# A change to a kernel

A Trainium2 kernel in Tile. Each change is traced through the code before it is run; then its result is given, and at the end why.

## The inputs

From the reference program:

~~~python
kernel_name = 'mk_decoder_postln_d4_seqx_r8_d5ea24'
~~~

The reference program's inputs, by name, type and shape:

~~~text
x: float32 [32, 64, 128]
ctx_1024: float32 [32, 64, 128]
mask_1x1xSxS2_bk0: bool [1, 1, 64, 64]
mask_Bx1x1xS2_ik0: int32 [32, 1, 1, 64]
mask_1x1xSxS2_ik0: int32 [1, 1, 64, 64]
L0_attn_wq: float32 [128, 128]
L0_attn_bq: float32 [128]
L0_attn_wk: float32 [128, 128]
L0_attn_bk: float32 [128]
L0_attn_wv: float32 [128, 128]
L0_attn_bv: float32 [128]
L0_attn_wo: float32 [128, 128]
L0_attn_bo: float32 [128]
L0_xattn_Wq_c: float32 [128, 128]
L0_xattn_bq_c: float32 [128]
L0_xattn_Wk_s: float32 [128, 128]
L0_xattn_bk_s: float32 [128]
L0_xattn_Wv_s: float32 [128, 128]
L0_xattn_bv_s: float32 [128]
L0_xattn_Wq_s: float32 [128, 128]
L0_xattn_bq_s: float32 [128]
L0_xattn_Wk_c: float32 [128, 128]
L0_xattn_bk_c: float32 [128]
L0_xattn_Wv_c: float32 [128, 128]
L0_xattn_bv_c: float32 [128]
L0_xattn_Wg: float32 [128, 256]
L0_xattn_bg: float32 [128]
L0_ffn_wqkv: float32 [2, 128, 1536]
L0_ffn_q_scale: float32 [2, 64]
L0_ffn_k_scale: float32 [2, 64]
L0_ffn_wo: float32 [2, 512, 128]
L0_ffn_ln_g: float32 [2, 128]
L0_ffn_ln_b: float32 [2, 128]
L0_ffn_w1: float32 [2, 128, 682]
L0_ffn_b1: float32 [2, 682]
L0_ffn_w2: float32 [2, 341, 128]
L0_ffn_b2: float32 [2, 128]
L1_attn_wq: float32 [1024, 128]
L1_attn_w_kv_down: float32 [64, 128]
L1_attn_w_k_up: float32 [1024, 64]
L1_attn_w_v_up: float32 [1024, 64]
L1_attn_wo: float32 [128, 1024]
L1_xattn_Wq: float32 [128, 128]
L1_xattn_Wk: float32 [128, 128]
L1_xattn_Wv: float32 [128, 128]
L1_xattn_Wo: float32 [128, 128]
L1_xattn_bo: float32 [128]
L1_ffn_Wr: float32 [8, 128]
L1_ffn_br: float32 [8]
L1_ffn_W1: float32 [8, 512, 128]
L1_ffn_b1: float32 [8, 512]
L1_ffn_W2: float32 [8, 128, 512]
L1_ffn_b2: float32 [8, 128]
L2_attn_Wq: float32 [128, 128]
L2_attn_bq: float32 [128]
L2_attn_Wk: float32 [128, 128]
L2_attn_bk: float32 [128]
L2_attn_Wv: float32 [128, 128]
L2_attn_bv: float32 [128]
L2_attn_Wo: float32 [128, 128]
L2_attn_bo: float32 [128]
L2_xattn_Wq: float32 [128, 128]
L2_xattn_bq: float32 [128]
L2_xattn_Wk: float32 [128, 128]
L2_xattn_bk: float32 [128]
L2_xattn_Wv: float32 [128, 128]
L2_xattn_bv: float32 [128]
L2_xattn_Wo: float32 [128, 128]
L2_xattn_bo: float32 [128]
L2_ffn_gate_w: float32 [128, 8]
L2_ffn_gate_b: float32 [8]
L2_ffn_w1: float32 [8, 128, 512]
L2_ffn_b1: float32 [8, 512]
L2_ffn_w2: float32 [8, 512, 128]
L2_ffn_b2: float32 [8, 128]
L3_attn_Wq: float32 [128, 128]
L3_attn_bq: float32 [128]
L3_attn_Wk: float32 [128, 128]
L3_attn_bk: float32 [128]
L3_attn_Wv: float32 [128, 128]
L3_attn_bv: float32 [128]
L3_attn_Wo: float32 [128, 128]
L3_attn_bo: float32 [128]
L3_attn_token_positions: int32 [256]
L3_xattn_Wq: float32 [128, 128]
L3_xattn_bq: float32 [128]
L3_xattn_Wk: float32 [128, 128]
L3_xattn_bk: float32 [128]
L3_xattn_Wv: float32 [128, 128]
L3_xattn_bv: float32 [128]
L3_ffn_kernel: bfloat16 [128, 128]
L3_ffn_input_scale: float32 [1]
L3_ffn_kernel_scale: float32 [1]
L3_ffn_bias: bfloat16 [128]
~~~

## The kernel

This version passes the check below. Parts that the changes do not touch are left out, as marked.

~~~python
import math
from contextlib import ExitStack
import ml_dtypes
import numpy as np
import concourse.bass as bass
import concourse.tile as tile
from concourse import mybir
from concourse._compat import with_exitstack
F32 = mybir.dt.float32
BF16 = mybir.dt.bfloat16
I32 = mybir.dt.int32
U8 = mybir.dt.uint8
U32 = mybir.dt.uint32
# ... lines 14 to 16 left out
P = 128
B, S, D = 32, 64, 128
NT = B * S
NBLK = 4
TB = NT // NBLK
BPB = B // NBLK
TPB = TB // P
CAP = 80
NEXP = 8
NTT = NT // P
NTL = NTT + NEXP - 1
XR = D + 4
SORTED = NEXP * NT + NEXP * P - P
# ... lines 30 to 34 left out
def _constants():
# ... lines 36 to 53 left out
    pos = np.arange(S, dtype=f)
# ... lines 55 to 59 left out
    for name, th in (("r0", th0), ("r3", th3)):
        th = th.astype(f)[:, (p % 8) // 2].T
        cos, sin = np.cos(th), np.sin(th) * sgn8
        s8 = f(1.0 / math.sqrt(8))
# ... lines 64 to 72 left out
    half = np.arange(0, 64, 2, dtype=f)
    base = (half + f(0.4 * 64)) / f(1.4 * 64)
# ... lines 75 to 94 left out
        self.rows, self.n, self.at, self.pieces = rows, 0, {}, []
# ... lines 96 to 98 left out
        self.at[name] = (self.n, a.shape[1], a.shape[0])
# ... lines 100 to 106 left out
def _packs(i):
# ... lines 108 to 115 left out
    first = ("ident", "ident2", "causal", "head4", "r0")
# ... lines 117 to 120 left out
    def attn8(name, pre, names, rope=False, bias=True, out=True):
        wq, wk, wv, wo = (np.asarray(i[pre + n]) for n in names[:3] + (names[3] if out else names[2],))
        pc = dict(wq=wq.T, wk=wk.T, wv=wv.T)
        if out:
            pc["wo"] = wo.T
        if bias:
            bq, bk, bv = (np.asarray(i[pre + n]) for n in names[4:6] + ("bv",))
            pc.update(bq=col(bq), bk=col(bk), bv=col(bv))
        if rope:
            pc.update(wqs=wq[swap].T, wks=wk[swap].T, bqs=col(bq[swap]), bks=col(bk[swap]))
        pack(name, **pc)
# ... lines 132 to 170 left out
    row = lambda v: np.asarray(v).reshape(1, -1)
# ... lines 172 to 187 left out
    at = {n: pk.at for n, pk in packs.items()}
# ... lines 189 to 214 left out
def bc(ap, axis, n):
    ap = ap.unsqueeze(axis)
    shape = list(ap.shape)
    shape[axis] = n
    return ap.to_broadcast(shape)
# ... lines 220 to 222 left out
    def at(self, step, place, f):
        self.work.setdefault((step, place), []).append(f)
# ... lines 225 to 228 left out
class Decoder:
    def __init__(self, ctx, tc, ins, at, out):
        self.tc, self.nc, self.ins, self.at, self.out = tc, tc.nc, ins, at, out
# ... lines 232 to 239 left out
    def ps8(self, tag, name):
        n = 1024 if tag == "S" else 512
        return self.psum.tile([P, n], F32, tag=tag, name=name, bufs=self.BUFS8[tag])
    def sb(self, shape, tag, bufs, dt=F32):
        return self.work.tile(shape, dt, tag=tag, name=tag, bufs=bufs)
    def q2(self, shape, name, dt=F32):
        return self.work.tile(shape, dt, tag="q2", name=name, bufs=self.NQ[0])
    def q4(self, shape, name, dt=F32):
        return self.work.tile(shape, dt, tag="q4", name=name, bufs=self.NQ[1])
    def const(self, shape, name, dt=F32, bufs=1):
        return self.keep.tile(shape, dt, tag=name, name=name, bufs=bufs)
    def once(self, shape, name, dt=F32):
        return self.sb(shape, name, 1, dt)
    def load(self, tile_, src):
        self.nc.sync.dma_start(tile_, src)
    ROTATING = dict(
# ... lines 256 to 258 left out
    def load_pack(self, name):
        n = self.ins[name].shape[1]
        tag, bufs = self.ROTATING.get(name, ("w_" + name, 1))
# ... lines 262 to 265 left out
        src = self.ins[name]
        if src.shape[0] == 1:
            src = src[0].partition_broadcast(P)
        self.load(t[:, :n], src)
        return {k: t[:r if r > 1 else P, o : o + w] for k, (o, w, r) in self.at[name].items()}
    def mm(self, out, lhsT, rhs, start=True, stop=True):
        self.nc.tensor.matmul(out, lhsT=lhsT, rhs=rhs, start=start, stop=stop)
    def tt(self, out, a, b, op, eng=None):
        (eng or self.nc.vector).tensor_tensor(out=out, in0=a, in1=b, op=op)
    def setup(self):
# ... lines 276 to 278 left out
        self.xt, self.xT, self.xfull = [], [], [None] * NBLK
        w = {}
        w["l0a"] = self.load_pack("l0a")
        for b in range(NBLK):
            xT = self.const([P, TB], "xT", bufs=5)
# ... lines 284 to 305 left out
        self.ident = self.c["ident"]
# ... lines 307 to 309 left out
        nc.vector.tensor_copy(self.identb, self.c["ident"])
        self.causal = self.const([P, 64], "causal", BF16)
        nc.vector.tensor_copy(self.causal, self.c["causal"])
        self.ones = self.const([P, P], "ones")
        nc.gpsimd.memset(self.ones, 1.0)
        self.tokens = self.const([P, NTT], "tokens", I32)
# ... lines 316 to 328 left out
    def clear(self, sp, first):
        self.cleared = []
        zero = {}
        def start():
            z = zero[0] = self.q2([P, 3, XR], "zero")
            self.nc.gpsimd.memset(z, 0.0)
            self.nc.gpsimd.memset(z.bitcast(I32)[:, :, D:], 1 << 16)
        def part(dst, o, n, m, d):
# ... lines 337 to 340 left out
        parts = [(self.sorted_x, i * P * 15, 5, 3, XR) for i in range(9)]
# ... lines 342 to 344 left out
    def rstd(self, var, n):
        nc = self.nc
        r = self.sb([P, TPB], "rstd", 4)
        nc.gpsimd.tensor_scalar(r[:, :n], var, EPS, None, ALU.add)
        self.tt(r[:, :n], r[:, :n], self.nhalf[:, :n], ALU.pow, nc.gpsimd)
        return r
    def layernorm(self, z, last=False):
        nc = self.nc
        st = self.sb([P, TPB, 6], "bnst", 3)
        mv = self.sb([P, TPB, 2], "bnmv", 3)
# ... lines 355 to 366 left out
    def transposed(self, x):
        ps = self.ps("M", "xTps")
        for t in range(TPB):
            self.nc.tensor.transpose(ps[:, t * P : (t + 1) * P], x[:, t, :], self.ident)
        xT = self.const([P, TB], "xT", bufs=5)
        self.nc.scalar.copy(xT, ps)
        return xT
    def residual(self, x, row):
# ... lines 375 to 413 stand in the diff
        got = {}
        def proj(wname, x):
            ps = self.ps8("G", "proj")
            self.mm(ps, w[wname], x)
            return ps
        def turned(wname, bname, x, tab, o):
            ps, ps2 = proj(wname, x), proj(wname + "s", x)
            t1 = self.q2([P, TB], "rot")
            nc.vector.scalar_tensor_tensor(v3(o), v3(ps), w[bname], bc(tab[:, 0:64], 1, BPB), ALU.add, ALU.mult)
# ... lines 423 to 429 stand in the diff
                turned("wq", "bq", self.xT[blk], rope[:, 0:128], qT)
            elif "bq" in w:
                nc.scalar.activation(qT, proj("wq", self.xT[blk]), AF.Identity, bias=bqs, scale=scale)
            else:
                nc.scalar.mul(qT, proj("wq", self.xT[blk]), scale)
        def k_part():
            kT = self.q2([P, TB], "k8")
            if rope is not None:
                turned("wk", "bk", src(blk), rope[:, 128:256], kT)
            elif "bk" in w:
                nc.scalar.activation(kT, proj("wk", src(blk)), AF.Identity, bias=w["bk"], scale=1.0)
            else:
                nc.scalar.copy(kT, proj("wk", src(blk)))
# ... lines 443 to 449 stand in the diff
            p3 = self.ps8("G", "vps").rearrange("p (b h d) -> p b h d", h=8, d=8)
            wv = w["wv"].rearrange("p (h u d) -> p h u d", u=2, d=8)
            for b in range(BPB):
                for u in range(2):
                    self.mm(p3[64 * u : 64 * u + 64, b], x[:, b * S : (b + 1) * S], wv[:, :, u, :])
            v = got["v"] = self.v8[blk % 2]
# ... lines 456 to 462 stand in the diff
        ps = self.ps8("S", "s8")
        kind, m = mask[0], mask[0] and getattr(self, mask[1])
        for h in range(2):
            o = ps[:, h * 512 : (h + 1) * 512]
            o4 = o.rearrange("p (n h k) -> p n h k", n=2, k=S)
            g = 2 * gg + h
            if kind == "all":
                self.mm(o.rearrange("p (h k) -> p h k", k=S), self.identb, bc(m, 1, 8), True, False)
            elif kind == "batch":
# ... lines 472 to 487 left out
        mx = self.sb([P, 16], "mx8", 4)
# ... lines 489 to 493 left out
    def attn8_turn(self, pr):
        flat = pr.rearrange("p h k -> p (h k)")
        out = []
        for h in range(2):
            ps = self.ps8("G", "ptps").rearrange("p (n q) -> p n q", q=P)
            for j in range(4):
                c = (4 * h + j) * P
                self.nc.tensor.transpose(ps[:, j, :], flat[:, c : c + P], self.ident)
            o = self.q2([P, 4, P], "pT")
# ... lines 503 to 510 stand in the diff
            w = setup["w"] = self.w[name]
            setup["row"] = row
            if has_out and "bv" in w:
                ps = self.ps8("G", "bvps")
                self.mm(ps[:, 0:D], w["bv"].to_broadcast([P, P]), w["wo"])
                setup["row"] = self.sb([P, D], "borow", 2)
                self.tt(setup["row"], ps[:, 0:D], row, ALU.add)
            if rope is None and "bq" in w:
                setup["bqs"] = self.sb([P, 1], "bqs", 2)
# ... lines 520 to 526 stand in the diff
            blk, pp = divmod(m, 2)
            prs[n] = self.attn8_scores(blk, pp, gg, prep[blk][0], mask)
        def turn(n):
            pTs[n] = self.attn8_turn(prs.pop(n))
        def values(n):
            m, gg = divmod(n, 2)
            blk, pp = divmod(m, 2)
            if gg == 0:
                os_[m] = self.ps8("G", "o8")
# ... lines 536 to 550 left out
        def normal(m):
# ... lines 552 to 554 left out
            a = self.sb([P, 2, D], "a256", 3)
            self.tt(a.rearrange("p n (h d) -> p n h d", d=8), o3[:, :, :, 0:8], bc(rec, 3, 8), ALU.mult)
            os_[m] = a
        def turn_a(m):
            ps = self.ps8("G", "aT")
            a = os_.pop(m)
            for i in range(2):
                nc.tensor.transpose(ps[:, i * P : (i + 1) * P], a[:, i, :], self.ident)
# ... lines 563 to 572 stand in the diff
                ps = self.ps8("G", "y8")
                aT = os_.pop(m)
                for j in range(2):
# ... lines 576 to 589 stand in the diff
            sp.at(base + n + 2, 5, lambda n=n: values(n))
        for m in range(2 * NBLK):
# ... lines 592 to 597 stand in the diff
        st, cols = [{} for _ in range(NBLK)], {}
        def start():
            w = self.w[name]
            for n, b, f in (("hbg", "bg", 0.5), ("bqc", "bqc", s), ("bqs", "bqs", s)):
                cols[n] = self.once([P, 1], "c_" + n)
                nc.vector.tensor_scalar(cols[n], w[b], f, None, ALU.mult)
        def project(blk):
            w = self.w[name]
            xT, cT = self.xT[blk], self.ctxT[blk]
# ... lines 607 to 614 left out
        def values(blk):
            w = self.w[name]
            xT, cT = self.xT[blk], self.ctxT[blk]
# ... lines 618 to 625 left out
        def score(blk):
# ... lines 627 to 635 left out
            mx = self.sb([P, 8], "mx8", 4)
# ... lines 637 to 640 left out
            sm = self.sb([P, 8], "rec", 3)
# ... lines 642 to 657 left out
        def gate(blk):
# ... lines 659 to 677 left out
        for blk in range(NBLK):
# ... lines 679 to 684 left out
    def rope64(self, ps, cos, sin):
        s = ps.rearrange("p (c h d) -> p c h d", c=2, d=64)
        t1 = self.q4([P, 2, 8, 64], "turn")
# ... lines 688 to 699 left out
    def scores64(self, qT, kT, nh):
        nc = self.nc
        ps = self.ps8("S", "s64")
# ... lines 703 to 713 left out
        mx = self.sb([P, 2, nh], "mx8", 4)
# ... lines 715 to 720 left out
    def normal64(self, p3, nh):
        nc = self.nc
        sm = self.sb([P, 2 * nh], "rec", 3)
# ... lines 724 to 752 left out
    def tiles64(self, sp, first, n, project, twist, turn, nh, wo, done):
        st = {}
        ys = {}
        def start(i):
            st[i] = project(i)
        def rope(i):
# ... lines 759 to 790 left out
    def local_transformer(self, sp, base, names):
        nc = self.nc
        cur, tabs = {}, []
        def tables():
# ... lines 795 to 799 left out
        def shifted(l, blk):
            if l == 0:
                src, cur[l, blk] = self.xT[blk], self.xt[blk]
            else:
                src = self.ps8("G", "hps")
# ... lines 805 to 835 left out
        def twist(i, t):
            ps, rn = t
            tab = tabs[i // 16]
            full = lambda a: a.unsqueeze(2).to_broadcast([P, 2, 8, 64])
            t1 = self.rope64(ps, full(tab[:, :, 0, :]), full(tab[:, :, 1, :]))
# ... lines 841 to 849 left out
        def done(i, y):
# ... lines 851 to 856 left out
        def normed(l, blk):
# ... lines 858 to 863 left out
            st = self.sb([P, TPB, 6], "bnst", 3)
            mv = self.sb([P, TPB, 2], "bnmv", 3)
# ... lines 866 to 895 left out
        def second(l, blk):
            w, hs = self.w[names[l]], ff.pop((l, blk))
            x1 = x1s.pop((l, blk))
            xb = self.residual(x1, self.rows[f"l0f_b2{l}"])
# ... lines 900 to 920 left out
    def latent_attn(self, sp, base, name):
        nc = self.nc
        tab = self.c["r1"].rearrange("p (c s d) -> p c s d", c=2, d=64)
        lats, zs = {}, {}
# ... lines 925 to 929 left out
        def project(i):
            w = self.w[name]
            blk, t = divmod(i, TPB)
            xT, lat = self.xT[blk], lats[blk]
            tok = slice(t * P, (t + 1) * P)
            full = lambda a: a.unsqueeze(1).unsqueeze(1).to_broadcast([P, 2, 8, 64])
# ... lines 936 to 964 left out
        def done(i, y):
            blk, t = divmod(i, TPB)
            if t == 1:
                zs[blk] = self.q2([P, TPB, D], "z")
            r = slice(t - 1, t + 1)
            self.tt(zs[blk][:, r, :], y, self.xt[blk][:, r, :], ALU.add)
            if t == TPB - 1:
                self.norm(blk, zs.pop(blk), pool=False)
        self.tiles64(sp, base, 16, project, lambda i, t: t, turn, 8, lambda i: self.w[name]["wo"], done)
        for blk in range(NBLK):
            sp.at(base + 4 * blk - 1, 7, lambda blk=blk: latent(blk))
# ... lines 976 to 1022 stand in the diff
        ).ins
        for d in done:
            self.tc.declare_no_dep(i, d, reason="rows of different tokens")
        self.after(i, behind)
        done.append(i)
    def after(self, ins, done):
        dep = mybir.DependencyInfo(mybir.DependencyClass.Sync, mybir.DependencyReason.DATA)
        for d in done:
# ... lines 1031 to 1071 stand in the diff
        AHEAD = 3
        def fetch():
            big = self.big.rearrange("p (e n) -> p e n", e=NEXP)
# ... lines 1075 to 1082 stand in the diff
            whole = self.once([P, 8], "whole", I32)
            self.tt(whole, ps[:, 0:8], self.c["less1"], ALU.subtract)
            nc.vector.tensor_scalar(whole, whole, 7, 7, ALU.logical_shift_right, ALU.logical_shift_left)
            size = self.once([P, 8], "size")
            nc.vector.tensor_copy(size, whole)
            ends = [self.once([P, 8], f"ends{i}") for i in range(2)]
            cur = size
            for i, n in enumerate((1, 2, 4)):
# ... lines 1091 to 1101 left out
            rows = self.once([P, NTL], "tile_rows")
# ... lines 1103 to 1107 left out
            for j in range(NTL):
                if j % 3 == 0:
                    xg[j // 3] = self.q2([P, 3, XR], "xsorted")
                row = number(1, j, SORTED - P, mybir.EngineType.SP)
# ... lines 1112 to 1114 left out
        def number(i, j, most, engine):
# ... lines 1116 to 1119 left out
        def weights(j):
# ... lines 1121 to 1127 left out
        def turn(j):
            ps = self.ps8("G", "xsT")
            nc.tensor.transpose(ps[:, 0:P], xg[j // 3][:, j % 3, 0:D], self.ident)
            xT = self.sb([P, P], "xsT", 3)
# ... lines 1132 to 1146 left out
        def second(j):
# ... lines 1148 to 1158 left out
        def tile_(j):
            if j == 0:
                turn(0)
                turn(1)
            if j + 2 < NTL:
                turn(j + 2)
            hidden(j)
            if j:
# ... lines 1167 to 1176 stand in the diff
        self.routed(
# ... lines 1178 to 1191 stand in the diff
        NS = NEXP * CAP
        wts = [self.big[:, e * EROW : (e + 1) * EROW] for e in range(NEXP)]
        def fetch():
            for e, w in enumerate(wts):
# ... lines 1196 to 1208 stand in the diff
                n = min(3, NEXP - g)
                xg[g // 3] = self.q2([P, 3, XR], "chosen")
                self.load_after(xg[g // 3][0:CAP, 0:n, :], v[:, g : g + n, :], k["done"])
        def turn(e):
            ps = self.ps8("G", "xsT")
            nc.tensor.transpose(ps[:, 0:CAP], xg[e // 3][0:CAP, e % 3, 0:D], self.ident[0:CAP, 0:CAP])
            st[e] = self.sb([P, P], "xsT", 3)[:, 0:CAP]
            nc.scalar.copy(st[e], ps[:, 0:CAP])
# ... lines 1217 to 1224 left out
        def second(e):
# ... lines 1226 to 1235 left out
        def tile_(e):
            if e == 0:
                turn(0)
                turn(1)
            if e + 2 < NEXP:
                turn(e + 2)
            hidden(e)
            if e:
# ... lines 1244 to 1253 stand in the diff
                nc.vector.scalar_tensor_tensor(
                    z[b][:, t, :], z[b][:, t, :], k["gate"][:, n : n + 1], self.xt[b][:, t, :], ALU.mult, ALU.add
                )
            self.norm(b, z.pop(b), False if b else "both")
        self.routed(
# ... lines 1259 to 1268 stand in the diff
    def masks(self):
        nc = self.nc
        m8 = self.q2([P, S], "m1_u8", U8)
        for r in range(2):
            self.load(m8[64 * r : 64 * r + 64, :], self.ins["m1"])
        self.mask1 = self.const([P, S], "mask1", BF16)
        nc.vector.tensor_scalar(self.mask1, m8, 0.0, MASKED, ALU.is_equal, ALU.mult)
        s32 = self.q2([P, S], "m3s_i32", I32)
# ... lines 1277 to 1284 left out
        self.mask3 = self.const([P, B // 2, S], "mask3", BF16)
        nc.vector.tensor_scalar(self.mask3, p32, 0.0, MASKED, ALU.is_equal, ALU.mult)
        self.tt(self.mask3, self.mask3, bc(sub, 1, B // 2), ALU.min)
    def high(self, dst, v):
        self.nc.vector.tensor_scalar(dst.bitcast(I32), v.bitcast(I32), -4096, None, ALU.bitwise_and)
    def scale_parts(self, s):
        nc = self.nc
        p = self.sb([P, 4], "sparts", 2)
        nc.vector.reciprocal(p[:, 0:1], s)
        nc.vector.tensor_scalar(p[:, 1:2], p[:, 0:1], -1.0, None, ALU.mult)
# ... lines 1295 to 1325 stand in the diff
            k["sc"] = self.once([P, 1], "fscale")
# ... lines 1327 to 1354 stand in the diff
    k.setup()
    rows = k.rows
    x, c = (lambda b: k.xT[b]), (lambda b: k.ctxT[b])
    s8 = 1.0 / math.sqrt(8)
    late = lambda sp, step, name: sp.at(step, 0, lambda: k.w.update({name: k.load_pack(name)}))
    sp = Steps()
    sp.at(18, 7, k.masks)
    k.clear(sp, 34)
    k.attn8(sp, 0, "l0a", rope=k.c["r0"], row=rows["l0a_bo"], mask=("all", "causal"))
    k.gated_xattn(sp, 14, "l0x")
    late(sp, 14, "l2x")
    n = 14 + 9
    k.local_transformer(sp, n, ("l0f0", "l0f1"))
    late(sp, n + 9, "l0f1")
# ... lines 1369 to 1395 stand in the diff
        tc.manual_schedule(engines={mybir.EngineType.PE}),
    ):
        sp.run()
def kernel(**inputs):
    import concourse.bacc as bacc
    from concourse.bass_utils import run_bass_kernel_spmd
    arrays, at = _host(inputs)
    nc = bacc.Bacc("TRN2", target_bir_lowering=False, num_devices=1)
    ins = {
# ... lines 1405 to 1412 left out
~~~

## The check

Each version is built for the chip and then run in the instruction-level simulator with its race detector on. The run must end, and the outputs must be finite and agree with the reference within bounds. A version can fail by a data race, a semaphore race, a deadlock, NaN or inf, wrong values, a read of memory that it has not written, or a refusal by the build. The simulator fills memory that was never written with NaN and refuses most reads of bytes that still belong to an earlier tile. Tile gives a tile its slot at its first write; tiles of one tag take their slots in the order in which the code first writes them, while other ready work may be reordered; a deadlock over slots is found when the kernel is built.

## Change 1, to the kernel above

~~~diff
--- before.py
+++ after.py
@@ -375,39 +375,46 @@
         r = self.q2([P, TPB, D], "resid")
         self.tt(r, x, bc(row, 1, TPB), ALU.add, self.nc.gpsimd)
         return r
-    def norm(self, blk, z, pool=True, number=False):
-        nc = self.nc
+    def norm(self, blk, z, pool=True, number=False, part=(0, TPB)):
+        nc = self.nc
+        t0, n = part
         st = self.sb([P, TPB, 6], "bnst", 3)
         mv = self.sb([P, TPB, 2], "bnmv", 3)
-        for t in range(TPB):
-            nc.vector.bn_stats(st[:, t, :], z[:, t, :])
+        for t in range(n):
+            nc.vector.bn_stats(st[:, t, :], z[:, t0 + t, :])
             nc.vector.bn_aggr(mv[:, t, :], st[:, t, :])
-        r = self.rstd(mv[:, :, 1], TPB)
-        full = self.const([P, TPB, XR], "x", bufs=5)
-        x = full[:, :, 0:D]
-        if number:
-            nc.gpsimd.tensor_copy(full.bitcast(I32)[:, :, D:], bc(self.tokens[:, blk * TPB : (blk + 1) * TPB], 2, XR - D))
-        half = TPB // 2 if pool == "both" else 0
+        r = self.rstd(mv[:, 0:n, 1], n)
+        if t0 == 0:
+            full = self.xfull[blk] = self.const([P, TPB, XR], "x", bufs=5)
+            self.xt[blk], self.xT[blk] = full[:, :, 0:D], None
+            if number:
+                nc.gpsimd.tensor_copy(
+                    full.bitcast(I32)[:, :, D:], bc(self.tokens[:, blk * TPB : (blk + 1) * TPB], 2, XR - D)
+                )
+        x = self.xt[blk]
+        half = n // 2 if pool == "both" else 0
         if half or pool is None or pool:
             eng = nc.gpsimd if pool and not half else nc.vector
-            for t in range(half, TPB):
+            for t in range(half, n):
                 eng.tensor_scalar(
-                    x[:, t, :], z[:, t, :], mv[:, t, 0:1], r[:, t : t + 1], ALU.subtract, ALU.mult
+                    x[:, t0 + t, :], z[:, t0 + t, :], mv[:, t, 0:1], r[:, t : t + 1], ALU.subtract, ALU.mult
                 )
         if half or pool is False:
             nb = self.sb([P, TPB], "nb", 3)
-            nc.vector.scalar_tensor_tensor(nb, mv[:, :, 0], -1.0, r[:, 0:TPB], ALU.mult, ALU.mult)
-            for t in range(half or TPB):
-                nc.scalar.activation(x[:, t, :], z[:, t, :], AF.Identity, bias=nb[:, t : t + 1], scale=r[:, t : t + 1])
-        self.xt[blk], self.xT[blk], self.xfull[blk] = x, None, full
-    def turn_x(self, blk):
+            nc.vector.scalar_tensor_tensor(nb[:, 0:n], mv[:, 0:n, 0], -1.0, r[:, 0:n], ALU.mult, ALU.mult)
+            for t in range(half or n):
+                nc.scalar.activation(
+                    x[:, t0 + t, :], z[:, t0 + t, :], AF.Identity, bias=nb[:, t : t + 1], scale=r[:, t : t + 1]
+                )
+    def turn_x(self, blk, part=(0, TPB)):
+        t0, n = part
         ps = self.ps8("G", "xTps")
-        for t in range(TPB):
-            self.nc.tensor.transpose(ps[:, t * P : (t + 1) * P], self.xt[blk][:, t, :], self.ident)
-        xT = self.const([P, TB], "xT", bufs=5)
-        self.nc.scalar.copy(xT, ps)
-        self.xT[blk] = xT
-    def attn8_prep(self, blk, w, src, rope, scale, bqs):
+        for t in range(n):
+            self.nc.tensor.transpose(ps[:, t * P : (t + 1) * P], self.xt[blk][:, t0 + t, :], self.ident)
+        if t0 == 0:
+            self.xT[blk] = self.const([P, TB], "xT", bufs=5)
+        self.nc.scalar.copy(self.xT[blk][:, t0 * P : (t0 + n) * P], ps[:, 0 : n * P])
+    def attn8_prep(self, blk, w, src, rope, scale, bqs, quick):
         nc = self.nc
         head = self.c["head4"]
         v3 = lambda t: t.rearrange("p (b s) -> p b s", s=S)
@@ -423,7 +430,7 @@
             nc.vector.scalar_tensor_tensor(
                 v3(t1), v3(ps2), w[bname + "s"], bc(tab[:, 64:128], 1, BPB), ALU.add, ALU.mult
             )
-            self.tt(o, o, t1, ALU.add, nc.gpsimd)
+            self.tt(o, o, t1, ALU.add, nc.vector if quick else nc.gpsimd)
         def q_part():
             qT = got["q"] = self.q2([P, TB], "q8")
             if rope is not None:
@@ -443,7 +450,10 @@
             got["k"] = []
             for i in range(2):
                 kx = self.q4([P, 2, TB], "kx")
-                self.tt(kx, bc(kT, 1, 2), bc(head[:, 2 * i : 2 * i + 2], 2, TB), ALU.mult, nc.gpsimd)
+                eng = nc.vector if quick and i else nc.gpsimd
+                self.wide = eng.tensor_tensor(
+                    out=kx, in0=bc(kT, 1, 2), in1=bc(head[:, 2 * i : 2 * i + 2], 2, TB), op=ALU.mult
+                ).ins
                 got["k"].append(kx)
         def v_part():
             x = src(blk)
@@ -456,7 +466,7 @@
             for u in range(2):
                 r = slice(64 * u, 64 * u + 64)
                 nc.scalar.copy(v[r, :, :, u, 0:8], p3[r])
-        return got, (q_part, k_part, v_part)
+        return got, (k_part, q_part, v_part)
     def attn8_scores(self, blk, pp, gg, prep, mask):
         nc = self.nc
         qT, kx = prep["q"], prep["k"]
@@ -503,8 +513,9 @@
             self.nc.scalar.copy(o, ps)
             out.append(o)
         return out
-    def attn8(self, sp, base, name, src=None, rope=None, scale=1.0, row=None, mask=(None, None), has_out=True, number=False):
-        nc = self.nc
+    def attn8(self, sp, base, name, src=None, rope=None, scale=1.0, row=None, mask=(None, None), has_out=True, split=False, number=False):
+        nc = self.nc
+        quick = src is None
         src = src or (lambda b: self.xT[b])
         setup, prep, prs, pTs, os_, zs, rs = {}, {}, {}, {}, {}, {}, {}
         def start():
@@ -520,7 +531,7 @@
                 nc.vector.tensor_scalar(setup["bqs"], w["bq"], scale, None, ALU.mult)
         def prepare(blk, i):
             if i == 0:
-                prep[blk] = self.attn8_prep(blk, setup["w"], src, rope, scale, setup.get("bqs"))
+                prep[blk] = self.attn8_prep(blk, setup["w"], src, rope, scale, setup.get("bqs"), quick and blk == 0)
             prep[blk][1][i]()
         def score(n):
             m, gg = divmod(n, 2)
@@ -563,10 +574,11 @@
             aT = self.sb([P, 2, P], "aT", 2)
             nc.scalar.copy(aT, ps[:, 0:256].rearrange("p (n q) -> p n q", q=P))
             os_[m] = aT
+        def resid(blk):
+            rs[blk] = self.xt[blk] if setup["row"] is None else self.residual(self.xt[blk], setup["row"])
         def out(m):
             blk, i = divmod(m, 2)
             if i == 0:
-                rs[blk] = self.xt[blk] if setup["row"] is None else self.residual(self.xt[blk], setup["row"])
                 zs[blk] = self.q2([P, TPB, D], "z")
             z, x = (t[:, 2 * i : 2 * i + 2, :] for t in (zs[blk], rs[blk]))
             if has_out:
@@ -576,14 +588,25 @@
                     self.mm(ps[:, j * D : (j + 1) * D], aT[:, j, :], setup["w"]["wo"])
                 self.tt(z, ps[:, 0:256].rearrange("p (t d) -> p t d", d=D), x, ALU.add)
             else:
-                self.tt(z, os_.pop(m), x, ALU.add, nc.gpsimd)
-            if i == 1:
-                self.norm(blk, zs.pop(blk), None if number and blk == NBLK - 1 else True, number)
+                self.tt(z, os_.pop(m), x, ALU.add, nc.vector if halved(blk) else nc.gpsimd)
+        def halved(blk):
+            return split and blk == NBLK - 1
+        def normal_x(m):
+            blk, i = divmod(m, 2)
+            if halved(blk):
+                self.norm(blk, zs[blk], None, number, (2 * i, 2))
+            elif i == 1:
+                self.norm(blk, zs.pop(blk), True, number)
         sp.at(base - 4, 3, start)
         for blk in range(NBLK):
             for i in range(3):
                 sp.at(base + 4 * blk - 4 + i, 4, lambda blk=blk, i=i: prepare(blk, i))
-            sp.at(base + 4 * blk + 8, 6, lambda blk=blk: self.turn_x(blk))
+            sp.at(base + 4 * blk + 2, 5.5, lambda blk=blk: resid(blk))
+            if halved(blk):
+                sp.at(base + 17, 5.5, lambda blk=blk: self.turn_x(blk, (0, 2)))
+                sp.at(base + 20, 6, lambda blk=blk: self.turn_x(blk, (2, 2)))
+            else:
+                sp.at(base + 4 * blk + 8, 6, lambda blk=blk: self.turn_x(blk))
         for n in range(4 * NBLK):
             sp.at(base + n, 0, lambda n=n: score(n))
             sp.at(base + n + 2, 2, lambda n=n: turn(n))
@@ -592,6 +615,7 @@
             if has_out:
                 sp.at(base + 2 * m + 4, 1, lambda m=m: turn_a(m))
             sp.at(base + 2 * m + 4, 3, lambda m=m: out(m))
+            sp.at(base + 2 * m + 4, 3.01 if has_out or halved(m // 2) else 5.5, lambda m=m: normal_x(m))
     def gated_xattn(self, sp, base, name):
         nc = self.nc
         s = 1.0 / math.sqrt(D)
@@ -976,47 +1000,46 @@
             sp.at(base + 4 * blk + 9, 3, lambda blk=blk: self.turn_x(blk))
     def route(self, lg, oh, gate=None):
         nc = self.nc
-        mx = self.sb([P, TPB], "rmx", 4)
+        n = lg.shape[1]
+        mx = self.sb([P, TPB], "rmx", 4)[:, 0:n]
         nc.vector.tensor_reduce(mx, lg, AX.X, ALU.max)
         if gate is not None:
             self.tt(lg, lg, bc(mx, 2, 8), ALU.subtract)
             nc.scalar.activation(lg, lg, AF.Exp)
-            sm = self.sb([P, TPB], "rmx", 4)
+            sm = self.sb([P, TPB], "rmx", 4)[:, 0:n]
             nc.vector.tensor_reduce(sm, lg, AX.X, ALU.add)
             nc.vector.reciprocal(sm, sm)
             self.tt(lg, lg, bc(sm, 2, 8), ALU.mult)
             mx = gate
             nc.vector.tensor_reduce(mx, lg, AX.X, ALU.max)
-        rank = bc(self.c["rank8"], 1, TPB)
+        rank = bc(self.c["rank8"], 1, n)
         self.tt(lg, lg, bc(mx, 2, 8), ALU.is_equal)
         self.tt(lg, lg, rank, ALU.mult)
-        rk = self.sb([P, TPB], "rmx", 4)
+        rk = self.sb([P, TPB], "rmx", 4)[:, 0:n]
         nc.vector.tensor_reduce(rk, lg, AX.X, ALU.max)
         self.tt(oh, rank, bc(rk, 2, 8), ALU.is_equal)
-    def tally(self, st, blk, base):
+    def tally(self, st, t0, n, base):
         before = st["before"] = self.sb([P, TPB + 1, 8], "before", 3)
         last = st.get("sum", base)
         self.nc.gpsimd.tensor_copy(before[:, 0, :], last)
-        for t in range(TPB):
-            self.tt(before[:, t + 1, :], last, st["oh"][:, blk * TPB + t, :], ALU.add)
+        for t in range(n):
+            self.tt(before[:, t + 1, :], last, st["oh"][:, t0 + t, :], ALU.add)
             last = before[:, t + 1, :]
         st["sum"] = last
-    def rank(self, st, blk):
-        n = TPB * NEXP
-        ps = self.ps8("G", "inc")
-        oh = st["oh"][:, blk * TPB : (blk + 1) * TPB, :]
-        self.mm(ps[:, 0:n], self.c["tri"], oh.rearrange("p t e -> p (t e)"), True, False)
-        self.mm(ps[:, 0:n], self.ones, st["before"][:, 0:TPB, :].rearrange("p t e -> p (t e)"), False, True)
-        return ps[:, 0:n].rearrange("p (t e) -> p t e", e=8)
-    def rows_of(self, st, blk, pos):
-        nc = self.nc
-        oh = st["oh"][:, blk * TPB : (blk + 1) * TPB, :]
-        own = self.sb([P, TPB, 8], "own", 2)
-        self.tt(own, pos, oh, ALU.mult)
-        slot = self.sb([P, TPB], "slot_f", 2)
+    def rank(self, st, t0, n):
+        ps = self.ps8("G", "inc")[:, 0 : n * NEXP]
+        oh = st["oh"][:, t0 : t0 + n, :]
+        self.mm(ps, self.c["tri"], oh.rearrange("p t e -> p (t e)"), True, False)
+        self.mm(ps, self.ones, st["before"][:, 0:n, :].rearrange("p t e -> p (t e)"), False, True)
+        return ps.rearrange("p (t e) -> p t e", e=8)
+    def rows_of(self, st, t0, n, pos):
+        nc = self.nc
+        own = self.sb([P, TPB, 8], "own", 2)[:, 0:n, :]
+        self.tt(own, pos, st["oh"][:, t0 : t0 + n, :], ALU.mult)
+        slot = self.sb([P, TPB], "slot_f", 2)[:, 0:n]
         nc.vector.tensor_reduce(slot, own, AX.X, ALU.add)
-        at = st["at", blk] = self.sb([P, TPB], "slot", 3, U32)
-        nc.vector.tensor_copy(at, slot)
+        at = st["at", t0] = self.sb([P, TPB], "slot", 4, U32)
+        nc.vector.tensor_copy(at[:, 0:n], slot)
     def scatter(self, dst, src, at, done, behind, bound):
         i = self.nc.gpsimd.indirect_dma_start(
             dst, bass.IndirectOffsetOnAxis(at, 0), src, None, bounds_check=bound, oob_is_err=False
@@ -1031,41 +1054,46 @@
             self.tc.add_manual_dep(ins, d.name, dep, reason="rows of all tokens")
     def load_after(self, tile_, src, done):
         self.after(self.nc.sync.dma_start(tile_, src).ins, done)
-    def logits(self, st, blk, part, wr, br):
-        if part == 0:
-            st["lg", blk] = self.sb([P, TPB, 8], "lg", 3)
-        ps = self.ps8("G", "rps")[:, 0:16].rearrange("p (t e) -> p t e", e=8)
-        for i in range(2):
-            t = 2 * part + i
-            self.mm(ps[:, i, :], self.xT[blk][:, t * P : (t + 1) * P], wr)
-        self.tt(st["lg", blk][:, 2 * part : 2 * part + 2, :], ps, bc(br, 1, 2), ALU.add)
     def routed(self, sp, st, ready, wr, br, base, rows, dst, bound, gated):
-        def choose(blk):
-            if blk == 0:
+        def logits(t0, i):
+            if i == 0:
+                st["lg", t0] = self.sb([P, TPB, 8], "lg", 3)
+            blk, t = divmod(t0 + i, TPB)
+            ps = self.ps8("G", "rps")[:, 0:16].rearrange("p (t e) -> p t e", e=8)
+            for j in range(2):
+                self.mm(ps[:, j, :], self.xT[blk][:, (t + j) * P : (t + j + 1) * P], wr)
+            self.tt(st["lg", t0][:, i : i + 2, :], ps, bc(br, 1, 2), ALU.add)
+        def choose(t0, n):
+            if t0 == 0:
                 st["oh"] = self.once([P, NTT, 8], "oh_all")
                 st["gate"] = self.once([P, NTT], "gate_all")
-            t = slice(blk * TPB, (blk + 1) * TPB)
-            self.route(st.pop(("lg", blk)), st["oh"][:, t, :], st["gate"][:, t] if gated else None)
-            self.tally(st, blk, self.c[base])
-        def scatter(blk, t):
+            t = slice(t0, t0 + n)
+            self.route(st.pop(("lg", t0))[:, 0:n, :], st["oh"][:, t, :], st["gate"][:, t] if gated else None)
+            self.tally(st, t0, n, self.c[base])
+        def scatter(t0, t):
+            blk, i = divmod(t0 + t, TPB)
             self.scatter(
-                dst, self.xfull[blk][:, t, :], st["at", blk][:, t : t + 1], st["done"], self.cleared, bound
+                dst, self.xfull[blk][:, i, :], st["at", t0][:, t : t + 1], st["done"], self.cleared, bound
             )
-        for b, n in enumerate(ready):
-            if b == NBLK - 1:
-                places = [(n, 7), (n, 7), (n, 7.1), (n, 8)] + [(n, 8)] * 4
-            else:
-                places = [(n + 1, 1.5), (n + 1, 4.5), (n + 1, 5.5), (n + 2, 4.5)]
-                places += [(n + 2, 4.6)] * 4 if b == NBLK - 2 else [(n + 3 + t // 2, 2 + t % 2 * 3) for t in range(4)]
-            for i in range(2):
-                sp.at(*places[i], lambda b=b, i=i: self.logits(st, b, i, wr, br))
-            sp.at(*places[2], lambda b=b: choose(b))
-            sp.at(*places[3], lambda b=b: rows(b))
-            for t in range(TPB):
-                sp.at(*places[4 + t], lambda b=b, t=t: scatter(b, t))
+        n = ready
+        pieces = [
+            (0, 4, (n + 1, 1.5), (n + 1, 4.5), (n + 1, 5.6), (n + 3, 1.5), [(n + 3 + t // 2, 2.5 + t % 2 * 3) for t in range(4)]),
+            (4, 4, (n + 5, 1.5), (n + 5, 4.5), (n + 5, 5.6), (n + 7, 1.5), [(n + 7 + t // 2, 2.5 + t % 2 * 3) for t in range(4)]),
+            (8, 4, (n + 9, 1.5), (n + 9, 4.5), (n + 9, 5.6), (n + 10, 3.3), [(n + 10, 3.4)] * 4),
+            (12, 2, (n + 10, 0.5), None, (n + 10, 0.6), (n + 10, 3.6), [(n + 10, 3.7)] * 2),
+            (14, 2, (n + 12, 7), None, (n + 12, 7.1), (n + 12, 8), [(n + 12, 8)] * 2),
+        ]
+        for t0, m, first, second, chosen, ranked, scattered in pieces:
+            sp.at(*first, lambda t0=t0: logits(t0, 0))
+            if second:
+                sp.at(*second, lambda t0=t0: logits(t0, 2))
+            sp.at(*chosen, lambda t0=t0, m=m: choose(t0, m))
+            sp.at(*ranked, lambda t0=t0, m=m: rows(t0, m))
+            for t, at in enumerate(scattered):
+                sp.at(*at, lambda t0=t0, t=t: scatter(t0, t))
     def token_rows(self, i, b):
         return self.token_y[i][b * TB : (b + 1) * TB, :].rearrange("(t p) d -> p t d", p=P)
-    def sorted_experts(self, sp, name, ready, fetched, tiles, back):
+    def sorted_experts(self, sp, name, ready, fetched, tiles, back, later):
         nc = self.nc
         k = dict(done=[], y=[])
         wts, xg, st, ys, z = {}, {}, {}, {}, {}
@@ -1075,8 +1103,8 @@
             src = self.ins["l1f_w"].rearrange("(e p) n -> p e n", p=P)
             for e in range(0, NEXP, 2):
                 self.load(big[:, e : e + 2, :], src[:, e : e + 2, :])
-        def rows(blk):
-            self.rows_of(k, blk, self.rank(k, blk))
+        def rows(t0, n):
+            self.rows_of(k, t0, n, self.rank(k, t0, n))
         def tables():
             ps = self.ps8("G", "cnt")
             self.mm(ps[:, 0:8], self.ones, k["sum"])
@@ -1167,10 +1195,9 @@
                 second(j - 1)
             if j == NTL - 1:
                 second(j)
-        def rows_back():
-            for b in range(NBLK):
-                z[b] = self.q2([P, TPB, D], "z")
-                self.load_after(z[b], self.token_rows(0, b), k["y"])
+        def rows_back(b):
+            z[b] = self.q2([P, TPB, D], "z")
+            self.load_after(z[b], self.token_rows(0, b), k["y"] + ([self.wide] if b else []))
         def added(b):
             self.tt(z[b], z[b], self.xt[b], ALU.add)
             self.norm(b, z.pop(b), False if b else "both")
@@ -1178,14 +1205,16 @@
             sp, k, ready, self.w[name]["wr"], self.rows["l1f_br"], "base1", rows, self.sorted_x, None, False
         )
         sp.at(*fetched, fetch)
-        sp.at(ready[3], 8.1, tables)
+        sp.at(ready + 12, 8.1, tables)
         for j, at in enumerate(tiles):
             sp.at(*at, lambda j=j: tile_(j))
-        sp.at(tiles[-1][0], tiles[-1][1] + 0.05, rows_back)
+        sp.at(tiles[-1][0], tiles[-1][1] + 0.05, lambda: rows_back(0))
+        for b in range(1, NBLK):
+            sp.at(*later, lambda b=b: rows_back(b))
         for b in range(NBLK):
             sp.at(*back[b], lambda b=b: added(b))
             sp.at(back[b][0], back[b][1] + 0.1, lambda b=b: self.turn_x(b))
-    def capacity_experts(self, sp, name, ready, fetched, tiles, back):
+    def capacity_experts(self, sp, name, ready, fetched, tiles, back, later):
         nc = self.nc
         k = dict(done=[], y=[])
         xg, st, ys, z = {}, {}, {}, {}
@@ -1196,13 +1225,13 @@
                 self.load(w[:, 0 : 4 * P], self.ins[name + "_w1"][e])
                 self.load(w[:, 4 * P : 8 * P].rearrange("p (c d) -> p c d", d=P), self.ins[name + "_w2"][e])
                 self.load(w[0:CAP, 8 * P : 8 * P + D], self.ins[name + "_b2"][0, e * D : (e + 1) * D].partition_broadcast(CAP))
-        def rows(blk):
-            ps = self.rank(k, blk)
-            over = self.sb([P, TPB, 8], "over", 2)
-            self.tt(over, ps, bc(self.c["last2"], 1, TPB), ALU.is_gt)
-            pos = self.sb([P, TPB, 8], "pos", 2)
+        def rows(t0, n):
+            ps = self.rank(k, t0, n)
+            over = self.sb([P, TPB, 8], "over", 2)[:, 0:n, :]
+            self.tt(over, ps, bc(self.c["last2"], 1, n), ALU.is_gt)
+            pos = self.sb([P, TPB, 8], "pos", 2)[:, 0:n, :]
             nc.vector.scalar_tensor_tensor(pos, over, 65536.0, ps, ALU.mult, ALU.add)
-            self.rows_of(k, blk, pos)
+            self.rows_of(k, t0, n, pos)
         def loads():
             v = self.chosen_x.rearrange("(e p) d -> p e d", p=CAP)
             for g in range(0, NEXP, 3):
@@ -1244,10 +1273,9 @@
                 second(e - 1)
             if e == NEXP - 1:
                 second(e)
-        def rows_back():
-            for b in range(NBLK):
-                z[b] = self.q2([P, TPB, D], "z")
-                self.load_after(z[b], self.token_rows(1, b), k["y"])
+        def rows_back(b):
+            z[b] = self.q2([P, TPB, D], "z")
+            self.load_after(z[b], self.token_rows(1, b), k["y"] + ([self.wide] if b else []))
         def added(b):
             for t in range(TPB):
                 n = b * TPB + t
@@ -1259,10 +1287,12 @@
             sp, k, ready, self.w[name]["wr"], self.rows["l2f_br"], "base2", rows, self.chosen_x, NS - 1, True
         )
         sp.at(*fetched, fetch)
-        sp.at(ready[3], 8.1, loads)
+        sp.at(ready + 12, 8.1, loads)
         for e, at in enumerate(tiles):
             sp.at(*at, lambda e=e: tile_(e))
-        sp.at(tiles[-1][0], tiles[-1][1] + 0.05, rows_back)
+        sp.at(tiles[-1][0], tiles[-1][1] + 0.05, lambda: rows_back(0))
+        for b in range(1, NBLK):
+            sp.at(*later, lambda b=b: rows_back(b))
         for b in range(NBLK):
             sp.at(*back[b], lambda b=b: added(b))
             sp.at(back[b][0], back[b][1] + 0.1, lambda b=b: self.turn_x(b))
@@ -1295,31 +1325,32 @@
         self.high(p[:, 2:3], s)
         self.tt(p[:, 3:4], s, p[:, 2:3], ALU.subtract)
         return p
-    def quotient(self, x, p, n):
-        nc = self.nc
-        h = self.q2([P, n], "qh")
-        e = self.q2([P, n], "qe")
-        nc.scalar.mul(h, x, p[:, 0:1])
-        self.high(h, h)
-        nc.vector.scalar_tensor_tensor(e, h, p[:, 2:3], x, ALU.mult, ALU.subtract)
-        nc.vector.scalar_tensor_tensor(e, h, p[:, 3:4], e, ALU.mult, ALU.add)
-        nc.vector.scalar_tensor_tensor(e, e, p[:, 1:2], h, ALU.mult, ALU.add)
-        return e
-    def to_e4m3fn(self, dst, v, n):
-        nc = self.nc
-        m = self.q2([P, n], "em")
-        nc.vector.tensor_scalar(m.bitcast(I32), v.bitcast(I32), 0x7F800000, None, ALU.bitwise_and)
-        nc.vector.tensor_scalar(m, m, 2.0**-6, 1.5 * 2.0**20, ALU.max, ALU.mult)
-        self.tt(v, v, m, ALU.add)
-        self.tt(v, v, m, ALU.subtract)
-        nc.vector.tensor_scalar(m, v, 7.3e35, 0.0, ALU.mult, ALU.mult)
-        self.tt(dst, v, m, ALU.add)
-    def fp8_linear(self, sp, base):
-        nc = self.nc
-        k, xq = {}, {}
+    def rounding(self, dst, x, p, n):
+        nc = self.nc
+        h, e, m = (self.q2([P, n], name) for name in ("qh", "qe", "em"))
+        def start():
+            nc.scalar.mul(h, x, p[:, 0:1])
+            self.high(h, h)
+        def remainder():
+            nc.vector.scalar_tensor_tensor(e, h, p[:, 2:3], x, ALU.mult, ALU.subtract)
+            nc.vector.scalar_tensor_tensor(e, h, p[:, 3:4], e, ALU.mult, ALU.add)
+        def quotient():
+            nc.vector.scalar_tensor_tensor(e, e, p[:, 1:2], h, ALU.mult, ALU.add)
+            nc.vector.tensor_scalar(m.bitcast(I32), e.bitcast(I32), 0x7F800000, None, ALU.bitwise_and)
+            nc.vector.tensor_scalar(m, m, 2.0**-6, 1.5 * 2.0**20, ALU.max, ALU.mult)
+        def rounded():
+            self.tt(e, e, m, ALU.add)
+            self.tt(e, e, m, ALU.subtract)
+        def checked():
+            nc.vector.tensor_scalar(m, e, 7.3e35, 0.0, ALU.mult, ALU.mult)
+            self.tt(dst, e, m, ALU.add)
+        return start, remainder, quotient, rounded, checked
+    def fp8_linear(self, sp, base, prepared):
+        nc = self.nc
+        k, parts, xq, zs = {}, {}, {}, {}
         o = self.out.rearrange("(t p) d -> p t d", p=P)
         def weights():
-            kin = self.once([P, D], "kin", BF16)
+            kin = self.q2([P, D], "kin", BF16)
             self.load(kin, self.ins["l3f_k"])
             k["bias"] = self.once([P, D], "fbias", BF16)
             self.load(k["bias"], self.ins["l3f_b"][0].partition_broadcast(P))
@@ -1327,28 +1358,64 @@
             self.tt(k["sc"], self.rows["s_in"], self.rows["s_k"], ALU.mult)
             k["in"] = self.scale_parts(self.rows["s_in"])
             k["q"] = self.once([P, D], "kq", BF16)
-            self.to_e4m3fn(k["q"], self.quotient(kin, self.scale_parts(self.rows["s_k"]), D), D)
-        def rounded(blk):
-            xb = self.q2([P, TB], "xb", BF16)
-            nc.scalar.copy(xb, self.xT[blk])
-            q = xq[blk] = self.q2([P, TB], "xq", BF16)
-            self.to_e4m3fn(q, self.quotient(xb, k["in"], TB), TB)
-        def product(blk):
-            y = self.ps8("G", "y2")
-            q = xq.pop(blk)
-            for t in range(TPB):
-                self.mm(y[:, t * P : (t + 1) * P], q[:, t * P : (t + 1) * P], k["q"])
-            yb = self.q2([P, TPB, D], "yb", BF16)
+            for f in self.rounding(k["q"], kin, self.scale_parts(self.rows["s_k"]), D):
+                f()
+        def start(t0, n):
+            blk, t = divmod(t0, TPB)
+            xb = self.q2([P, TB], "xb", BF16)[:, 0 : n * P]
+            nc.scalar.copy(xb, self.xT[blk][:, t * P : (t + n) * P])
+            xq[t0] = self.q2([P, TB], "xq", BF16)[:, 0 : n * P]
+            parts[t0] = list(self.rounding(xq[t0], xb, k["in"], n * P))
+        def step(t0):
+            parts[t0].pop(0)()
+        def product(t0, n):
+            blk, t = divmod(t0, TPB)
+            y = self.ps8("G", "y2")[:, 0 : n * P]
+            q = xq.pop(t0)
+            for i in range(n):
+                self.mm(y[:, i * P : (i + 1) * P], q[:, i * P : (i + 1) * P], k["q"])
+            yb = self.q2([P, TPB, D], "yb", BF16)[:, 0:n, :]
             nc.scalar.mul(yb, y.rearrange("p (t d) -> p t d", d=D), k["sc"])
-            self.tt(yb, yb, bc(k["bias"], 1, TPB), ALU.add)
-            z = self.q2([P, TPB, D], "z")
-            self.tt(z, yb, self.xt[blk], ALU.add)
-            self.norm(blk, z, None)
-            nc.sync.dma_start(o[:, blk * TPB : (blk + 1) * TPB, :], self.xt[blk])
-        sp.at(base - 8, 6, weights)
-        for blk in range(NBLK):
-            sp.at(base + 4 * blk, 7, lambda blk=blk: rounded(blk))
-            sp.at(base + 4 * blk + 1, 7, lambda blk=blk: product(blk))
+            self.tt(yb, yb, bc(k["bias"], 1, n), ALU.add)
+            if t == 0:
+                zs[blk] = self.q2([P, TPB, D], "z")
+            self.tt(
+                zs[blk][:, t : t + n, :], yb, self.xt[blk][:, t : t + n, :], ALU.add, nc.gpsimd if n == TPB else nc.vector
+            )
+        def ended(t0, n):
+            blk, t = divmod(t0, TPB)
+            x = self.q2([P, TPB, D], "last")[:, 0:n, :]
+            self.last_norm(x, zs[blk][:, t : t + n, :], n, n < TPB)
+            nc.sync.dma_start(o[:, t0 : t0 + n, :], x)
+        sp.at(*prepared, weights)
+        pieces = []
+        for b in range(NBLK - 1):
+            s = base + 4 * b
+            pieces.append((4 * b, 4, [(s, 1.5), (s, 1.6), (s, 5.2), (s + 1, 2.2), (s + 1, 5.2), (s + 2, 2.2), (s + 2, 4.5), (s + 3, 2.2)]))
+        s = base + 9
+        pieces.append((12, 2, [(s, 3.6 + 0.01 * i) for i in range(8)]))
+        pieces.append((14, 2, [(s + 2, 7 + 0.01 * i) for i in range(8)]))
+        for t0, n, at in pieces:
+            fs = [lambda t0=t0, n=n: start(t0, n)] + [lambda t0=t0: step(t0)] * 5
+            fs += [lambda t0=t0, n=n: product(t0, n), lambda t0=t0, n=n: ended(t0, n)]
+            for place, f in zip(at, fs):
+                sp.at(*place, f)
+    def last_norm(self, x, z, n, quick):
+        nc = self.nc
+        st = self.sb([P, TPB, 6], "bnst", 3)
+        mv = self.sb([P, TPB, 2], "bnmv", 3)
+        for t in range(n):
+            nc.vector.bn_stats(st[:, t, :], z[:, t, :])
+            nc.vector.bn_aggr(mv[:, t, :], st[:, t, :])
+        r = self.rstd(mv[:, 0:n, 1], n)
+        if quick:
+            for t in range(n):
+                nc.vector.tensor_scalar(x[:, t, :], z[:, t, :], mv[:, t, 0:1], r[:, t : t + 1], ALU.subtract, ALU.mult)
+            return
+        nb = self.sb([P, TPB], "nb", 3)
+        nc.vector.scalar_tensor_tensor(nb[:, 0:n], mv[:, 0:n, 0], -1.0, r[:, 0:n], ALU.mult, ALU.mult)
+        for t in range(n):
+            nc.scalar.activation(x[:, t, :], z[:, t, :], AF.Identity, bias=nb[:, t : t + 1], scale=r[:, t : t + 1])
 @with_exitstack
 def decoder_kernel(ctx: ExitStack, tc: tile.TileContext, ins, at, out):
     k = Decoder(ctx, tc, ins, at, out)
@@ -1369,27 +1436,25 @@
     k.latent_attn(sp, n + 32, "l1a")
     late(sp, n + 28, "l1a")
     n = n + 48
-    k.attn8(sp, n, "l1x", c, scale=s8, row=rows["l1x_bo"], mask=("all", "mask1"), number=True)
-    ready = [n + 8 + 4 * b for b in range(NBLK)]
-    n = n + 21
+    k.attn8(sp, n, "l1x", c, scale=s8, row=rows["l1x_bo"], mask=("all", "mask1"), split=True, number=True)
+    ready, n = n + 8, n + 21
     tiles = [(n, 0.1 + 0.1 * j) for j in range(NTL)]
     n = n + 4
-    back = [(n - 4, 3.5), (n, 2), (n + 2, 6), (n + 4, 6)]
-    k.sorted_experts(sp, "l1f", ready, (n - 16, 7), tiles, back)
+    back, later = [(n - 4, 3.5), (n, 2), (n + 2, 6), (n + 4, 6)], (n - 1, 2)
+    k.sorted_experts(sp, "l1f", ready, (n - 16, 7), tiles, back, later)
     k.attn8(sp, n, "l2a", scale=s8, row=rows["l2a_bo"], mask=("heads", "alibi"))
-    k.attn8(sp, n + 16, "l2x", c, scale=s8, row=rows["l2x_bo"], number=True)
+    k.attn8(sp, n + 16, "l2x", c, scale=s8, row=rows["l2x_bo"], split=True, number=True)
     late(sp, n + 12, "l3a")
     late(sp, n + 28, "l3x")
     n = n + 16
-    ready = [n + 8 + 4 * b for b in range(NBLK)]
-    n = n + 21
+    ready, n = n + 8, n + 21
     tiles = [(n, 0.1 + 0.1 * j) for j in range(NEXP)]
     n = n + 4
-    back = [(n - 4, 3.5), (n, 2), (n + 2, 6), (n + 4, 6)]
-    k.capacity_experts(sp, "l2f", ready, (n - 14, 7), tiles, back)
+    back, later = [(n - 4, 3.5), (n, 2), (n + 2, 6), (n + 4, 6)], (n - 1, 2)
+    k.capacity_experts(sp, "l2f", ready, (n - 14, 7), tiles, back, later)
     k.attn8(sp, n, "l3a", rope=k.c["r3"], row=rows["l3a_bo"], mask=("all", "causal"))
-    k.attn8(sp, n + 16, "l3x", c, scale=s8, row=rows["l3x_bv"], mask=("batch", "mask3"), has_out=False)
-    k.fp8_linear(sp, n + 16 + 9)
+    k.attn8(sp, n + 16, "l3x", c, scale=s8, row=rows["l3x_bv"], mask=("batch", "mask3"), has_out=False, split=True)
+    k.fp8_linear(sp, n + 16 + 9, (n - 4, 1.5))
     with (
         tc.tile_pool(name="work", bufs=1) as k.work,
         tc.tile_pool(name="psum", bufs=1, space=bass.MemoryType.PSUM) as k.psum,
~~~

### Trace

1. Hunks in order.
- `norm`: gains `part`. `bnst`, `bnmv` and `nb` are partly used. `x` (bufs=5) is made only at `t0 == 0`.
- `turn_x`: gains `part`; PSUM tag G, `xT` bufs=5.
- `attn8_prep`: some work moves from gpsimd to vector, `self.wide` is recorded, and k_part comes before q_part.
- `attn8`: `resid`, `halved` and `normal_x` are added; block 3 may be split 2+2.
- `tally`, `rank`, `rows_of`: take `t0, n`; `route`: takes `n` from `lg.shape[1]`. Tags are `rmx`, `before` (3), `own`, `slot_f`, `slot` (3 to 4).
- `routed`: five pieces replace four blocks, with new places.
- Both expert functions: `rows(t0, n)`, `rows_back(b)`, and a dependency on `self.wide`.
- `rounding`, `fp8_linear`, `last_norm`: the final quantisation is cut into steps; `q2` tiles, output DMAs.
- `decoder_kernel`: scalar `ready`, `later`, `split`.

2. Does the split `norm` lose the old residual? For block 3, `resid(3)` runs at base+14, 5.5. `out(6)` runs at base+16, 3 and `normal_x(6)` at base+16, 3.01, which replaces `self.xt[3]`. `out(7)` at base+18, 3 slices `rs[3]`, which still names the old x or the residual tile. `zs[3]` stays in the dictionary on the split path, so `normal_x(7)` finds it. `part=(2, 2)` then writes x[:, 2:4] with mv columns 0 and 1, matching its own statistics. The residual survives.

3. Does `turn_x` in halves leave columns unwritten before a read? `turn_x(3,(0,2))` at base+17, 5.5 creates `xT` and writes columns 0:256 from `ps[:, 0:256]`. The second half at base+20, 6 writes 256:512. With ready = base+8, piece 12 reads at ready+10 = base+18, 0.5, columns 0:256 only. Piece 14 reads at ready+12 = base+20, 7, columns 256:512. Both come after their writers. The scatter reads XR columns; the `number` copy fills the tail of all four rows at `t0 == 0`. Closed.

4. Does the k/q reordering break a name? `got["q"]` and `got["k"]` are set by separate functions, and the first score for block 0 is at base, after prepare at base-4 to base-2. `turned` touches only its own tiles. The moved vector operations read SBUF and write SBUF, so the engine is legal for them.

5. Does `self.wide` exist before `rows_back(1)`? In the sorted experts `later` is (n-1, 2). The next attention's `prepare(0,0)` is at (n-4, 4), after `turn_x(0)` at (n-4, 3.6), and k_part records `.ins` there. The dependency therefore points to an earlier instruction, itself fed by block 0 of the same layer. No circular wait appears in this edge.

6. Routing order needs the five pieces run by hand. With n = ready:
- piece 0: choose (n+1, 5.6), rows (n+3, 1.5).
- piece 4: choose (n+5, 5.6), rows (n+7, 1.5).
- piece 8: logits (n+9, 1.5) and (n+9, 4.5), choose (n+9, 5.6), rows (n+10, 3.3).
- piece 12: logits (n+10, 0.5), choose (n+10, 0.6), rows (n+10, 3.6).
- piece 14: logits (n+12, 7), choose (n+12, 7.1), rows (n+12, 8).
Pieces 0 and 4 have choose and rows adjacent. Between piece 8's choose and its rows stands piece 12's choose. Does anything shared change there?

7. `choose` calls `self.tally(st, t0, n, self.c[base])`, which does `before = st["before"] = self.sb([P, TPB + 1, 8], "before", 3)`. The key carries no `t0`, unlike `("lg", t0)` and `("at", t0)`. `rank` reads `st["before"][:, 0:n, :]` when it is called.
For piece 0, tally writes columns 0 to 4 of tile A, and rank(0, 4) reads A[0:4], all written. For piece 4, the same holds with tile B. For piece 8, tally writes tile C columns 0..4. At (n+10, 0.6) piece 12's tally makes tile D and sets `st["before"]` to D. Its writes are `before[:, 0, :]`, then for t = 0, 1 `before[:, t + 1, :]`, so D columns 0, 1 and 2.
At (n+10, 3.3), `rows(8, 4)` calls `rank(k, 8, 4)`. Its second matmul takes `st["before"][:, 0:4, :]` from D. Column 3 is bytes 96 to 127 of the row in fp32, and no instruction writes it under D.

8. Could another writer or ordering close this? `st["sum"]` is separate. Steps' run loop is left out, but places within a step (7, 7.1, 8, 8.1 in the passing code) rely on ascending order, so 0.6 precedes 3.3. In the old schedule block 2's rows stood at its ready+2, two steps before block 3's choose at its ready, so the shared key was safe. With `before` at 3 buffers in rotation, D reuses bytes of an earlier tile; column 3 was last written under that tile. In either form, PE reads bytes that D does not own as written data. Beyond that, columns 0..2 hold counts after 12 token tiles, not 8, so the ranks of piece 8 would also be wrong.

9. Does the piece matter in both layers? `routed` is called from `sorted_experts` and `capacity_experts`; the first meets it in l1f. Piece 12's own rank(12, 2) at 3.6 reads D[0:2], written; piece 14 is likewise sound.

10. The final linear: piece t0=0 has start at B+9, 1.5, after `turn_x(0)` at B+8, 6. Piece 12 starts at B+18, 3.6, after the half turn at B+17, and piece 14 at B+20, 7. `zs[3]` is created by the product of 12, which precedes that of 14. `q2` depth is in left-out lines, so no slot total can be formed.

11. Weighing: the residual, `xT` halves and `wide` edges close. The `before` overwrite is fixed by the order of Python calls, hence certain on every schedule, and comes in the first routed layer, ahead of any output comparison. The forecast is a refused or unwritten read of column 3 of the `before` tile by the rank matmul of piece 8; wrong ranks stand behind it.

Verdict before the run: it reads memory that it has not written, or goes out of bounds (chance of passing: 4 in 100).

### Result

The version read memory that it had not written, or went out of bounds.

~~~text
RuntimeError: Attempt to read data for sbuf tensor before_9776 (id: 1224) accessed memory that's potentially conflicting with
  - before_9133 (line 244, id: 1147)
~~~

## Trying a fix

Steps 7 and 8 found it: the message's `before_9776`, id 1224, fits their tile D, whose unwritten column 3 overlaps bytes of `before_9133`, id 1147. A per-piece key in `tally` and `rank` returns piece 8's own tile, preserving the schedule.

~~~diff
--- before.py
+++ after.py
@@ -1020,5 +1020,5 @@
         self.tt(oh, rank, bc(rk, 2, 8), ALU.is_equal)
     def tally(self, st, t0, n, base):
-        before = st["before"] = self.sb([P, TPB + 1, 8], "before", 3)
+        before = st["before", t0] = self.sb([P, TPB + 1, 8], "before", 3)
         last = st.get("sum", base)
         self.nc.gpsimd.tensor_copy(before[:, 0, :], last)
@@ -1031,5 +1031,5 @@
         oh = st["oh"][:, t0 : t0 + n, :]
         self.mm(ps, self.c["tri"], oh.rearrange("p t e -> p (t e)"), True, False)
-        self.mm(ps, self.ones, st["before"][:, 0:n, :].rearrange("p t e -> p (t e)"), False, True)
+        self.mm(ps, self.ones, st["before", t0][:, 0:n, :].rearrange("p t e -> p (t e)"), False, True)
         return ps.rearrange("p (t e) -> p t e", e=8)
     def rows_of(self, st, t0, n, pos):
~~~

Each rank matmul now reads the tile its own tally wrote, so piece 8 gets four written columns and the counts after 8 token tiles. Three buffers suffice: piece 12 takes the slot of piece 0, long ranked, and piece 14 comes after piece 8's rank. Both expert layers share the patched lines. The remaining risk is a later fault in the split blocks or the `q2` rotation, whose depth is not printed. Chance of passing: 85 in 100.

The patched version passed the check.

The pass confirms the keyed lookup in both routed layers, and that no further fault, such as the feared `q2` one, stops the check; the patched version was not run on a chip. The counts that piece 8 now reads are those after 8, 9, 10 and 11 token tiles, not after 8 alone. The patch cures the fault: both changed lines are needed together, nothing of the change is given up and no order is added. Placing piece 12's `choose` after piece 8's `rows` would also mend it, at the cost of that interleaving.

## Why change 1 failed

The rule that decides the report is the simulator's refusal to read bytes that still belong to an earlier tile, given by the check. The lookup fault itself is in the code. Before the change one key was enough, because block 2's `rows` ran at base + 18, ahead of block 3's `choose` at base + 20. A chip would be harmed too (not run): piece 8 would add later counts and stale bytes, giving wrong slots.

The trace in hindsight. Step 7 decided it, on the places listed in step 6. Step 8 is false in "columns 0..2 hold counts after 12 token tiles, not 8": column 0 holds the count after 12, column 1 after 13 and column 2 after 14, where piece 8 needs 8, 9 and 10. Its conclusion of wrong ranks stands. Step 8 also rested on the left-out run order of `Steps`; the message agrees with that order. Step 10 left the `q2` depth open; the patched version does not touch it, and its pass settles for the check that the slots suffice.

To carry over. When a schedule is cut into more pieces or reordered, check every dictionary entry that one stage sets and a later stage reads. If the reader needs its own piece's value and another piece's setter can run in between, keep the value per piece, as with a key that carries the piece, or move that setter after the read. A running total such as `st["sum"]` may keep one key, since its readers want the latest value. In each case the tile's written columns must cover the read.
